# A change to a kernel

A Trainium2 kernel in raw Bass. Each change is traced through the code before it is run; then its result is given, and at the end why.

## The inputs

From the reference program:

~~~python
kernel_name = 'mk_metaformer_d1_conv_nhwc384_r4_dcdbd2'
~~~

The reference program's inputs, by name, type and shape:

~~~text
x: float32 [16, 56, 56, 96]
L0_conv_A: float32 [96, 96]
L0_conv_Bm: float32 [96, 96]
L0_conv_Cm: float32 [96, 96]
L0_conv_ln1_w: float32 [96]
L0_conv_ln1_b: float32 [96]
L0_conv_ln2_w: float32 [96]
L0_conv_ln2_b: float32 [96]
L0_conv_W1: float32 [96, 384]
L0_conv_b1: float32 [384]
L0_conv_W2: float32 [384, 96]
L0_conv_b2: float32 [96]
L0_ffn_gate_w: float32 [96, 4]
L0_ffn_gate_b: float32 [4]
L0_ffn_w1: float32 [4, 96, 384]
L0_ffn_b1: float32 [4, 384]
L0_ffn_w2: float32 [4, 384, 96]
L0_ffn_b2: float32 [4, 96]
~~~

## The kernel

This version passes the check below. Parts that the changes do not touch are left out, as marked.

~~~python
from contextlib import ExitStack
import concourse.bass as bass
from concourse import mybir
F32 = mybir.dt.float32
F32R = mybir.dt.float32r
I32 = mybir.dt.int32
U32 = mybir.dt.uint32
ALU = mybir.AluOpType
ACT = mybir.ActivationFunctionType
AX_X = mybir.AxisListType.X
P = 128
WIN = 7
TILES = WIN * WIN
SUBS = 8
C = 96
TOK = SUBS * P
BANK = 512
HALF_SUBS = SUBS // 2
HID = 384
KB = HID // P
EXPERTS = 4
N = TILES * TOK
# ... lines 23 to 25 left out
KR = C + 2
CG = C + EXPERTS
CGX = CG + EXPERTS
COL_X2, COL_BELOW, COL_T, COL_ID = 0, C, C + EXPERTS, 2 * C + EXPERTS
ROW = COL_ID + 1
PAIRS = ((0, 1), (0, 2), (0, 3), (1, 2), (1, 3), (2, 3))
TYPES = len(PAIRS)
BLK = BANK
BSUBS = BLK // P
BLOCKS = N // BLK + TYPES - 1
STRIDE = N + BLK
SPARE = TYPES * STRIDE
SPARE_BLOCKS = TYPES - 1
# ... lines 39 to 46 left out
ROW_RING = 3
UNITS = 2 * KB
# ... lines 49 to 51 left out
IN_RING = 4
# ... lines 53 to 56 left out
LN_R, LN_X, LN_T = 0, 1, 2
LN_SCALE = (1.0, 1.0 + EPS_1, 1.0)
LN_EPS = (EPS_1, EPS_C * EPS_1, EPS_T)
# ... lines 60 to 69 stand in the diff
    def take(self, pe, sem, value):
        if self.freed is not None:
            pe.wait_ge(*self.freed)
        self.freed = (sem, value)
def build_program(nc, x, x_chan, up_w, state_w, turned_w, mlp_down_w, down_w, gate_w, up_b, gate_b, down_b, ln_wb, out):
    ctx = ExitStack()
    def sb(name, shape, dt=F32):
        return ctx.enter_context(nc.sbuf_tensor(name, shape, dt))
    def ps(name, shape):
        return ctx.enter_context(nc.psum_tensor(name, shape, F32))
    def sem(name):
# ... lines 81 to 86 stand in the diff
        turn_ps = ps("turn_ps", [P, TOK])
        mix_ps = ps("mix_ps", [P, TOK])
        up_ps = ps("up_ps", [P, 2, BANK])
        y_ps = ps("y_ps", [P, BANK])
# ... lines 91 to 96 stand in the diff
        b_sc = sb("b_sc", [C, C])
        b_aug = sb("b_aug", [C + 1, CG])
# ... lines 99 to 101 left out
        a_aug = sb("a_aug", [C, CG])
# ... lines 103 to 111 left out
        ident = sb("ident", [P, P])
        earlier = sb("earlier", [P, P])
        earlier_r = sb("earlier_r", [P, P], F32R)
        ones_r = sb("ones_r", [P, P], F32R)
        ones = sb("ones", [P, P])
        neg_half = sb("neg_half", [P, 2, SUBS])
        euler = sb("euler", [P, BSUBS * EXPERTS])
        ids0 = sb("ids0", [P, SUBS])
# ... lines 120 to 126 stand in the diff
        x_in = sb("x_in", [P, X_RING, SUBS, C])
        x_raw_t = sb("x_raw_t", [C, XT_RING, TOK])
        rstd_t = sb("rstd_t", [C, TOK])
        x_t = sb("x_t", [C + 1, TOK])
        h_t = sb("h_t", [CG, TOK])
        xr_n = sb("xr_n", [P, SUBS, C])
        x_xr = sb("x_xr", [P, 2, SUBS, CG])
        y_hi = sb("y_hi", [KR, TOK], F32R)
        y_lo = sb("y_lo", [C, TOK], F32R)
        g = sb("g", [P, G_RING, BANK])
        y_sb = sb("y_sb", [CG, 2, BANK])
        rows = sb("rows", [P, ROW_RING, SUBS, ROW])
# ... lines 139 to 152 left out
        count = sb("count", [P, TYPES, SUBS], F32R)
        base = sb("base", [P, TYPES])
        offset = sb("offset", [P, TYPES])
# ... lines 156 to 158 left out
        found = sb("found", [P, TYPES])
        over = sb("over", [P, TYPES, N // BLK])
        n_blk = sb("n_blk", [P, TYPES + 1])
        last_blk = sb("last_blk", [P, TYPES + 1])
        first_blk = sb("first_blk", [P, TYPES + 1])
        nth = sb("nth", [P, TYPES + 1])
        mine = sb("mine", [P, TYPES + 1])
# ... lines 166 to 174 stand in the diff
        g_hi = sb("g_hi", [P, PART_RING, BANK], F32R)
        g_lo = sb("g_lo", [P, PART_RING, BANK], F32R)
        ex = sb("ex", [P, 2, BSUBS, EXPERTS])
        both = sb("both", [P, BSUBS, 2, EXPERTS])
        e_pair = sb("e_pair", [P, BSUBS, 2])
        sum_all = sb("sum_all", [P, BSUBS])
# ... lines 181 to 192 left out
        const_step = sem("const_step")
        ones_set = sem("ones_set")
        zeroed, rank_ones = sem("zeroed"), sem("rank_ones")
# ... lines 196 to 199 left out
        up_done, down_done, y_turned = sem("up_done"), sem("down_done"), sem("y_turned")
        ranked = sem("ranked")
        x_t_ok, h_t_ok, y_hi_ok = sem("x_t_ok"), sem("h_t_ok"), sem("y_hi_ok")
        gelu_done, y_copied, t_n_ok = sem("gelu_done"), sem("y_copied"), sem("t_n_ok")
# ... lines 204 to 206 left out
        shift_r_ok, shift_t_ok = sem("shift_r_ok"), sem("shift_t_ok")
        xr_n_ok, in_gate_ok, x_xr_ok = sem("xr_n_ok"), sem("in_gate_ok"), sem("x_xr_ok")
        xr_half_ok = sem("xr_half_ok")
        y_lo_ok, x2_ok = sem("y_lo_ok"), sem("x2_ok")
        gate_step, pos_step = sem("gate_step"), sem("pos_step")
        base_set, score_counted = sem("base_set"), sem("score_counted")
        var_ok = [sem(f"var_ok{k}") for k in range(3)]
# ... lines 214 to 221 stand in the diff
        rows_loaded = [sem(f"rows_loaded{i}") for i in range(IN_RING)]
        t_turned, t_hi_ok, t_lo_ok = sem("t_turned"), sem("t_hi_ok"), sem("t_lo_ok")
        up2_done, gelu2_done, hi_done, lo_done, down2_done = (
            sem(n) for n in ("up2_done", "gelu2_done", "hi_done", "lo_done", "down2_done"))
        y2_copied, y2_turned, ex_ok, weight_step, weight_ok, combined, idx_ok = (
            sem(n) for n in ("y2_copied", "y2_turned", "ex_ok", "weight_step", "weight_ok", "combined", "idx_ok"))
        stored = [sem(f"stored{i}") for i in range(OUT_RING)]
        block = ctx.enter_context(nc.Block())
        def f(ap):
            return ap.bitcast(F32)
        def half(h):
            return slice(h * BANK, (h + 1) * BANK)
        def sub(s):
# ... lines 235 to 240 stand in the diff
        def _(sp):
            def load_x(t):
                if t >= X_RING:
                    sp.wait_ge(x_xr_ok, t - X_RING + 1)
                sp.dma_start(x_in[:, t % X_RING, :, :].rearrange("p s c -> p (s c)"), x[t, :, :]).then_inc(
# ... lines 246 to 284 left out
            for i in range(SPARE_BLOCKS):
                at = SPARE + i * BLK
                sp.dma_start(sorted_rows[at:at + BLK, :].rearrange("(p s) c -> p (s c)", s=BSUBS),
                             pad_rows[:, :, :].rearrange("p s c -> p (s c)")).then_inc(spare_set, 16)
            for t in range(XT_RING, TILES):
                load_x_t(t)
                if t + X_RING - XT_RING < TILES:
                    load_x(t + X_RING - XT_RING)
# ... lines 293 to 318 stand in the diff
                at = expert_at(q)
                sp.dma_start(f(ew[:, q % EW_RING, 0:E_DHI]), expert_w[bass.ds(at, P), 0:E_DHI]).then_inc(ew_loaded[q % EW_RING], 16)
            def load_down(q):
                if q >= EW_RING:
                    sp.wait_ge(y2_copied, q - EW_RING + 1)
                at = expert_at(q)
# ... lines 325 to 331 left out
            load_rows(2)
            for b in range(1, BLOCKS):
# ... lines 334 to 339 stand in the diff
        def _(pool):
            pool.memset(ident[:, :], 0.0).then_inc(const_step, 1)
            pool.memset(ones[:, :], 1.0).then_inc(const_step, 1)
            pool.memset(neg_half[:, :, :], -0.5).then_inc(const_step, 1)
            pool.memset(euler[:, :], 2.718281828459045).then_inc(const_step, 1)
            pool.iota(ids0[:, :], pattern=[[1, SUBS]], base=0, channel_multiplier=SUBS,
                      allow_small_or_imprecise_dtypes=True).then_inc(const_step, 1)
            pool.memset(restart[:, :, :], 1.0).then_inc(const_step, 1)
            pool.iota(tau7[:, :], pattern=[[1, TYPES + 1]], base=0, channel_multiplier=0,
# ... lines 349 to 355 stand in the diff
            pool.memset(pad_rows[:, :, :], 0.0).then_inc(const_step, 1)
            pool.memset(vec[:, :, :], 0.0).then_inc(const_step, 1)
            pool.memset(beaten[:, :, :, :], 0.0).then_inc(const_step, 1)
            pool.wait_ge(const_step, 13)
            pool.affine_select(out=ident[:, :], in_=ident[:, :], compare_op=ALU.not_equal, fill=1.0,
                               base=0, pattern=[[-1, P]], channel_multiplier=1).then_inc(const_step, 1)
            pool.affine_select(out=earlier[:, :], in_=ones[:, :], compare_op=ALU.is_ge, fill=0.0,
                               base=-1, pattern=[[1, P]], channel_multiplier=-1).then_inc(const_step, 1)
            pool.memset(restart[:, :, 0:1], 0.0).then_inc(const_step, 1)
            pool.memset(pad_rows[:, :, COL_ID:ROW], NOWHERE).then_inc(const_step, 1)
            for k, (a, b) in enumerate(PAIRS):
                pool.memset(vec[:, 1, k:k + 1], float(P * a))
                ins = pool.memset(vec[:, 2, k:k + 1], float(P * b))
# ... lines 369 to 379 left out
            def rstd_of_x_and_t(t):
                which = slice(0 if tile(t) else 1, 2 if tile(t - 4) else 1)
                if tile(t):
                    pool.wait_ge(var_ok[LN_X], t + 1)
                if tile(t - 4):
                    pool.wait_ge(var_ok[LN_T], t - 3)
                if 2 <= t < TILES + 2:
                    pool.wait_ge(rstd_saved, 16 * (t - 1))
                if tile(t - 6):
                    pool.wait_ge(t_n_ok, t - 5)
                pool.tensor_tensor(rstd_xt[:, t % 2, which, :], var_eps[:, 1 + which.start:1 + which.stop, :],
                                   neg_half[:, which, :], ALU.pow).then_inc(rstd_xt_ok, 1)
            def scatter(t, subs):
                r = t % ROW_RING
                if subs[0] == 0:
                    pool.wait_ge(pos_step, POS_STEPS * (t + 1))
                    pool.wait_ge(t_n_ok, t + 1)
                    pool.tensor_scalar(rows[:, r, :, COL_ID], ids0[:, :], 1.0, float(t * TOK), ALU.mult, ALU.add).then_inc(id_ok, 1)
                    pool.wait_ge(id_ok, t + 1)
                for s in subs:
                    pool.indirect_dma_start(
                        out=sorted_rows[:, :], out_offset=bass.IndirectOffsetOnAxis(ap=pos[:, r, s:s + 1], axis=0),
                        in_=rows[:, r, s, :], in_offset=None).then_inc(scattered[r], 16)
            for p in periods():
# ... lines 404 to 413 left out
                if p == -3:
# ... lines 415 to 417 left out
                    pool.memset(f(y_hi[C:KR, :]), 1.0).then_inc(zeroed, 1)
                    pool.wait_ge(zeroed, 3)
            def powers(b):
                pool.wait_ge(rows_loaded[b % IN_RING], 16 * (b // IN_RING + 1))
                if b >= 2:
# ... lines 423 to 432 stand in the diff
                for s in range(BSUBS):
                    pool.indirect_dma_start(
                        out=out_rows, out_offset=bass.IndirectOffsetOnAxis(ap=idx[:, r, s:s + 1], axis=0),
                        in_=out_sb[:, r, s, :], in_offset=None, bounds_check=N - 1, oob_is_err=False).then_inc(stored[r], 16)
# ... lines 437 to 439 left out
        def _(act):
# ... lines 441 to 461 left out
            def normalise_xr(t, part):
# ... lines 463 to 465 left out
                        act.wait_ge(xr_turned, t)
                for s in range(part * HALF_SUBS, (part + 1) * HALF_SUBS):
# ... lines 468 to 479 stand in the diff
                if n >= G_RING:
                    act.wait_ge(down_done, n - G_RING + 1)
                act.activation(g[:, n % G_RING, :], up_ps[:, n % 2, :], ACT.Gelu).then_inc(gelu_done, 1)
            def copy_y(t, h):
                m = 2 * t + h
                act.wait_ge(down_done, KB * (m + 1))
                if m >= 2:
                    act.wait_ge(y_turned, m - 1)
# ... lines 488 to 493 stand in the diff
                    act.wait_ge(xr_turned, p + 1)
                    if p >= 1:
                        act.wait_ge(up_done, UNITS * p)
                    act.copy(y_hi[0:C, :], turn_ps[0:C, :]).then_inc(y_hi_ok, 1)
                if tile(r):
# ... lines 499 to 501 left out
                    act.copy(h_t[:, :], mix_ps[0:CG, :]).then_inc(h_t_ok, 1)
                if tile(p):
# ... lines 504 to 513 stand in the diff
                if tile(p):
                    gelu(p, 4)
# ... lines 516 to 531 left out
            def part_hi(n):
                act.wait_ge(gelu2_done, n + 1)
# ... lines 534 to 551 stand in the diff
            for b in range(BLOCKS):
                for u in range(UNITS):
                    n = UNITS * b + u
                    if n + AHEAD < UNITS * BLOCKS:
                        gelu2(n + AHEAD)
                    if u % KB == KB - 1:
                        copy_y2(n // KB)
                    if n + AHEAD < UNITS * BLOCKS:
# ... lines 560 to 565 stand in the diff
            dve.memset(c_aug[:, :], 0.0)
            dve.memset(b2_col[C:P, :], 0.0).then_inc(ones_set, 1)
# ... lines 568 to 594 left out
            def gate_columns():
# ... lines 596 to 599 left out
                dve.tensor_copy(b2_col[C:CG, 0:1], mix_ps[C:CG, BANK + (1 + KB) * EXPERTS:BANK + (1 + KB) * EXPERTS + 1])
                dve.tensor_copy(d_mlp[:, :, C:CG], mix_ps[:, BANK + EXPERTS:BANK + (1 + KB) * EXPERTS].rearrange(
                    "p (k e) -> p k e", k=KB)).then_inc(gate_sums, 1)
            def rank_weights():
                dve.wait_ge(const_step, CONSTS)
# ... lines 605 to 610 stand in the diff
                dve.tensor_tensor(b_lo[:, HID:], b_row[:, COL_E:], f(b_hi[:, HID:]), ALU.subtract).then_inc(later_prep, 1)
            def expert_up_lows():
                dve.wait_ge(act_prep, 1)
                dve.wait_ge(zeroed, 3)
                dve.tensor_tensor(w_lo[0:C, HID:], w_raw[:, COL_E:], f(w_hi[0:C, HID:]), ALU.subtract).then_inc(later_prep, 1)
# ... lines 616 to 618 left out
            def in_stats(k, t, src):
                for s in range(SUBS):
                    ins = dve.bn_stats(stats[:, k, s, :], src(s))
                ins.then_inc(stats_ok[k], 1)
            def variance(k, t, used):
                dve.wait_ge(stats_ok[k], t + 1)
                for s in range(SUBS):
                    ins = dve.bn_aggr(moment[:, k, s, :], stats[:, k, s, :])
                ins.then_inc(moment_ok[k], 1)
                dve.wait_ge(moment_ok[k], t + 1)
                if used[1] > 0:
                    dve.wait_ge(*used)
                dve.tensor_scalar(var_eps[:, k, :], moment[:, k, :, 1], LN_SCALE[k], LN_EPS[k], ALU.mult, ALU.add).then_inc(
                    var_ok[k], 1)
# ... lines 633 to 651 left out
            def shift_of_rows(t):
                if t >= 1:
                    dve.wait_ge(t_n_ok, t)
                dve.scalar_tensor_tensor(shift_t[:, :], in0=moment[:, LN_T, :, 0], scalar=-1.0,
                                         in1=rstd_xt[:, t % 2, 1, :], op0=ALU.mult, op1=ALU.mult).then_inc(shift_t_ok, 1)
# ... lines 657 to 664 left out
            def add_x2(t, h):
                m, s = 2 * t + h, slice(HALF_SUBS * h, HALF_SUBS * (h + 1))
                dve.wait_ge(y_turned, m + 1)
                if h == 0 and t >= ROW_RING:
                    dve.wait_ge(scattered[t % ROW_RING], 16 * SUBS * (t // ROW_RING))
                dve.wait_ge(x_xr_ok, t + 1)
                dve.tensor_tensor(rows[:, t % ROW_RING, s, COL_X2:COL_T], tok_y, x_xr[:, t % 2, s, :], ALU.add).then_inc(x2_ok, 1)
            def gate(t):
                def after(n):
                    dve.wait_ge(gate_step, GATE_STEPS * t + n)
# ... lines 675 to 698 left out
                for e in range(EXPERTS - 1):
                    n = EXPERTS - 1 - e
                    ins = dve.tensor_tensor(of_pair[:, k:k + n, :].rearrange("p k s -> p s k"), kept[:, :, e + 1:],
# ... lines 702 to 707 left out
                dve.tensor_tensor_scan(count[:, :, :].rearrange("p k s -> p (k s)"), restart[:, :, :].rearrange("p k s -> p (k s)"),
                                       of_pair[:, :, :].rearrange("p k s -> p (k s)"), 0.0, ALU.mult, ALU.add).then_inc(score_counted, 1)
            def positions(t):
                def after(n):
                    dve.wait_ge(pos_step, POS_STEPS * t + n)
# ... lines 713 to 721 stand in the diff
                dve.tensor_tensor(place[:, :, :], place[:, :, :], of_pair[:, :, :], ALU.mult).then_inc(pos_step, 1)
                after(3)
# ... lines 724 to 729 stand in the diff
                    dve.wait_ge(y_hi_ok, p + 1)
                    dve.tensor_tensor(y_lo[:, :], turn_ps[0:C, :], f(y_hi[0:C, :]), ALU.subtract).then_inc(y_lo_ok, 1)
                if tile(p - 1):
                    add_x2(p - 1, 1)
                    dve.wait_ge(x2_ok, 2 * p)
# ... lines 735 to 747 left out
                if tile(r):
                    dve.wait_ge(xr_summed, r + 1)
                    in_stats(LN_R, r, lambda s: mix_tok[:, s // HALF_SUBS, s % HALF_SUBS, 0:C])
# ... lines 751 to 760 stand in the diff
                    dve.wait_ge(rstd_xt_ok, p + 4)
                if tile(p + 3):
# ... lines 763 to 769 left out
                if p == 2:
                    expert_down_lows()
# ... lines 772 to 828 stand in the diff
                dve.tensor_reduce(sum_all[:, :], e, AX_X, ALU.add).then_inc(weight_step, 1)
                done(2)
                dve.tensor_reduce(e_pair[:, :, :], both[:, :, :, :], AX_X, ALU.add).then_inc(weight_step, 1)
                done(3)
                dve.tensor_reduce(sum_pair[:, :], e_pair[:, :, :], AX_X, ALU.add).then_inc(weight_step, 1)
# ... lines 834 to 845 left out
            def combine(q):
# ... lines 847 to 854 left out
                for s in range(BSUBS):
                    ins = dve.scalar_tensor_tensor(dst[:, s, :], in0=tok_ps[:, s * C:(s + 1) * C],
# ... lines 857 to 871 stand in the diff
                    if u == 1 and b >= 1:
                        combine(2 * b - 1)
# ... lines 874 to 877 left out
                        combine(2 * b)
                    if n + AHEAD < UNITS * BLOCKS:
# ... lines 880 to 885 stand in the diff
            turn, tok = Region(), Region()
            pe.wait_ge(first_loaded, 16 * FIRST_LOADS)
            pe.matmul(turn_ps[0:1, 0:C], ln_col[:, 1:2], w_raw[:, COL_B:COL_W1], start=True, stop=True)
            turn.take(pe, prep, 4)
            pe.matmul(turn_ps[0:1, BANK:BANK + HID], ln_col[:, 3:4], w_raw[:, COL_W1:COL_E],
# ... lines 891 to 930 left out
            def turn_y(t, h):
                m = 2 * t + h
                tok.take(pe, x2_ok, m + 1)
                pe.wait_ge(y_copied, m + 1)
                for s in range(HALF_SUBS):
                    ins = pe.transpose(tok_y[:, s, :], y_sb[:, m % 2, sub(s)], ident[0:CG, 0:CG])
                ins.then_inc(y_turned, 1)
# ... lines 938 to 946 left out
            def from_input(r):
# ... lines 948 to 950 left out
                for h in range(2):
                    ins = pe.matmul(mix_ps[0:CG, half(h)], b_aug[:, :], x_t[:, half(h)], start=(r == 0), stop=True)
                ins.then_inc(h_summed, 1)
            def sum_xr(r):
                pe.wait_ge(h_t_ok, r + 1)
# ... lines 956 to 961 stand in the diff
                    from_state(r)
                if tile(p - 1):
                    turn_y(p - 1, 1)
                if tile(r):
                    from_input(r)
                if tile(p):
# ... lines 968 to 979 stand in the diff
                    down(p, 0)
# ... lines 981 to 986 stand in the diff
                    down(p, 3)
                if p == -2:
                    gate_products()
                if tile(p):
                    turn_y(p, 0)
                    down(p, 4)
                    down(p, 5)
                if tile(r):
                    turn.take(pe, y_lo_ok, r + 1)
                    pe.wait_ge(xr_half_ok, r + 1)
# ... lines 997 to 1019 stand in the diff
                if n % UNITS == 0:
                    pe.wait_ge(t_lo_ok, b + 1)
                if k == 0:
                    pe.wait_ge(ew_loaded[(n // KB) % EW_RING], 16 * (n // KB // EW_RING + 1))
                if n >= UP_RING:
                    pe.wait_ge(gelu2_done, n - UP_RING + 1)
                t_hi, t_lo = y_hi[:, half(b % 2)], y_lo[:, half(b % 2)]
# ... lines 1027 to 1030 left out
            def down2(n):
# ... lines 1032 to 1042 left out
                pe.matmul(y2_bank(q), hi, g_lo[:, part, :], start=False, stop=(k == KB - 1)).then_inc(down2_done, 1)
            def turn_y2(q):
# ... lines 1045 to 1057 stand in the diff
                    if n + AHEAD < UNITS * BLOCKS:
                        up2(n + AHEAD)
                    down2(n)
                    if u == 0 and b + 1 < BLOCKS:
                        turn_t(b + 1)
                    if u == 1 and b >= 1:
# ... lines 1064 to 1069 stand in the diff
    import concourse.bacc as bacc
    from concourse.bass_utils import run_bass_kernel_spmd
# ... lines 1072 to 1101 left out
~~~

## The check

Each version is built for the chip and then run in the instruction-level simulator with its race detector on. The run must end, and the outputs must be finite and agree with the reference within bounds. A version can fail by a data race, a semaphore race, a deadlock, NaN or inf, wrong values, a read of memory that it has not written, or a refusal by the build. The simulator fills memory that was never written with NaN and refuses most reads of bytes that still belong to an earlier tile. The race detector takes semaphore waits and drains, with what follows from them, as order. Queue order serves between TensorE's matmuls and transposes, except in the row-tile case below; on another engine it does not order a compute instruction's write after an earlier compute instruction's read, whatever the distance. It also counts as data races, when nothing orders them, two engines on one PSUM bank and 32-partition quadrant, reads included; two matmuls from different row tiles of one tiling mode into one bank and quadrant; and two Pool instructions in which different Q7 cores both read or both write the same 16 partitions, the cores being counted from each operand's start partition. A wait on an engine's compute instruction covers its earlier compute instructions. Most reads of SBUF or PSUM bytes last written under another tensor's name are refused, padding included.

## Change 1, to the kernel above

~~~diff
--- before.py
+++ after.py
@@ -60,10 +60,16 @@
 FIRST_LOADS, GATE_LOADS, MLP_LOADS, LATER_LOADS = 4, 4, 3, 2
 GATE_SUMS = 4
 CONSTS = 21
+KNOWN = TILES - 6
+SOON = 48
+SECOND_AT = 14
+assert SOON <= ((KNOWN + 1) * TOK - TYPES * (BLK - 1)) // BLK
+LIST_STEPS, TAKEN_STEPS = 15, 2
+LEFT = HALF_SUBS + 2 * SUBS
 def tile(t):
     return 0 <= t < TILES
 def periods():
-    return range(-3, TILES + 3)
+    return range(-3, TILES)
 class Region:
     def __init__(self):
         self.freed = None
@@ -81,6 +87,8 @@
         return ctx.enter_context(nc.semaphore(name))
     sorted_rows = nc.dram_tensor("sorted_rows", (SPARE + SPARE_BLOCKS * BLK, ROW), F32, kind="Internal").ap()
     rstd_rows = nc.dram_tensor("rstd_rows", (TILES, TOK), F32, kind="Internal").ap()
+    block_list = nc.dram_tensor("block_list", (BLOCKS, 3), I32, kind="Internal").ap()
+    pair_list = nc.dram_tensor("pair_list", (BLOCKS, 2 * EXPERTS), F32, kind="Internal").ap()
     expert_w = nc.dram_tensor("expert_w", (EXPERTS * P, EW), F32, kind="Internal").ap()
     out_rows = out.rearrange("t p (s c) -> (t p s) c", c=C)
     with ctx:
@@ -91,6 +99,7 @@
         tok_ps = ps("tok_ps", [P, BANK])
         mix_tok = mix_ps[:, :].rearrange("p (b n) -> p b n", b=2)[:, :, 0:HALF_SUBS * CGX].rearrange(
             "p b (s c) -> p b s c", s=HALF_SUBS)
+        rank_ps = tok_ps[:, HALF_SUBS * CG:HALF_SUBS * CG + 2 * TYPES]
         tok_y = tok_ps[:, 0:HALF_SUBS * CG].rearrange("p (s c) -> p s c", s=HALF_SUBS)
         w_raw = sb("w_raw", [C, WCOLS])
         w_sc = sb("w_sc", [C, COL_E])
@@ -120,7 +129,7 @@
         restart = sb("restart", [P, TYPES, SUBS])
         tau7 = sb("tau7", [P, TYPES + 1])
         steps512 = sb("steps512", [P, TYPES, N // BLK])
-        part_no = sb("part_no", [P, 1])
+        part_no = sb("part_no", [P, 2])
         expert_cols = sb("expert_cols", [P, EXPERTS])
         vec = sb("vec", [P, 3, TYPES + 1])
         pad_rows = sb("pad_rows", [P, BSUBS, ROW])
@@ -166,9 +175,13 @@
         picked = sb("picked", [P, 3, TYPES + 1])
         blk = sb("blk", [P, 3])
         pair_1h = sb("pair_1h", [P, 2, EXPERTS])
-        spread = sb("spread", [P, BLOCKS + 1, 2 * EXPERTS])
-        pair_of = sb("pair_of", [P, BLOCKS + 1, 2, EXPERTS])
-        table = sb("table", [1, 3 * P], I32)
+        blk_i = sb("blk_i", [P, 3], I32)
+        rest = sb("rest", [P, TYPES + 1])
+        shifted = sb("shifted", [P, TYPES + 1])
+        first_soon = sb("first_soon", [P, TYPES + 1])
+        taken = sb("taken", [P, TYPES + 1])
+        pair_of = sb("pair_of", [P, BLOCKS, 2, EXPERTS])
+        table = sb("table", [1, 3 * BLOCKS], I32)
         pad_at = sb("pad_at", [1, TYPES], I32)
         ew = sb("ew", [P, EW_RING, EW_PITCH], F32R)
         rows2 = sb("rows2", [P, IN_RING, BSUBS, ROW])
@@ -214,8 +227,8 @@
         rstd_r_ok, rstd_xt_ok = sem("rstd_r_ok"), sem("rstd_xt_ok")
         id_ok = sem("id_ok")
         scattered = [sem(f"scattered{i}") for i in range(ROW_RING)]
-        table_step, table_turned, table_ok, pairs_spread, pair_ok = (
-            sem(n) for n in ("table_step", "table_turned", "table_ok", "pairs_spread", "pair_ok"))
+        list_step, pads_placed, list_saved, list_loaded, pairs_loaded = (
+            sem(n) for n in ("list_step", "pads_placed", "list_saved", "list_loaded", "pairs_loaded"))
         spare_set, padded = sem("spare_set"), sem("padded")
         ew_loaded = [sem(f"ew_loaded{i}") for i in range(EW_RING)]
         dw_loaded = [sem(f"dw_loaded{i}") for i in range(EW_RING)]
@@ -235,6 +248,8 @@
             return slice(s * P, (s + 1) * P)
         def up_bank(n):
             return (turn_ps[:, half(0)], turn_ps[:, half(1)], up_ps[:, 0, :], up_ps[:, 1, :])[n % UP_RING]
+        def t_bank(b):
+            return mix_ps[0:C, half(1)] if b == 0 else y_ps[0:C, :]
         def y2_bank(q):
             return mix_ps[0:C, half(q % 2)]
         @block.sync
@@ -293,26 +308,43 @@
                 turn_rstd(t)
                 if t == X_RING + 1:
                     save_experts()
-            sp.wait_ge(table_ok, 2)
-            for k in range(TYPES):
-                at = sp.value_load(pad_at[0:1, k:k + 1], min_val=0, max_val=SPARE - BLK)
-                sp.dma_start(sorted_rows[bass.ds(at, BLK), :].rearrange("(p s) c -> p (s c)", s=BSUBS),
-                             pad_rows[:, :, :].rearrange("p s c -> p (s c)")).then_inc(padded, 16)
+            def send_list(run):
+                blocks = slice(0, SOON) if run == 0 else slice(SOON, BLOCKS)
+                sp.wait_ge(list_step, run * (LIST_STEPS + TAKEN_STEPS) + LIST_STEPS)
+                sp.dma_start(block_list[blocks, :], blk_i[blocks, :]).then_inc(list_saved, 16)
+                sp.dma_start(pair_list[blocks, :], pair_1h[blocks, :, :].rearrange("p a e -> p (a e)")).then_inc(list_saved, 16)
+                sp.wait_ge(list_saved, 32 * (run + 1))
+                sp.dma_start(table[0:1, 3 * blocks.start:3 * blocks.stop],
+                             block_list[blocks, :].rearrange("(o b) i -> o (b i)", o=1)).then_inc(list_loaded, 16)
+                sp.dma_start(pair_of[:, blocks, :, :].rearrange("p b a e -> p (b a e)"),
+                             pair_list[blocks, :].rearrange("(o b) i -> o (b i)", o=1).to_broadcast(
+                                 [P, (blocks.stop - blocks.start) * 2 * EXPERTS])).then_inc(pairs_loaded, 16)
+                sp.wait_ge(list_loaded, 16 * (run + 1))
+            def write_pads():
+                sp.wait_ge(pads_placed, 1)
+                for k in range(TYPES):
+                    at = sp.value_load(pad_at[0:1, k:k + 1], min_val=0, max_val=SPARE - BLK)
+                    sp.dma_start(sorted_rows[bass.ds(at, BLK), :].rearrange("(p s) c -> p (s c)", s=BSUBS),
+                                 pad_rows[:, :, :].rearrange("p s c -> p (s c)")).then_inc(padded, 16)
+            def all_rows_there():
+                sp.wait_ge(spare_set, 16 * SPARE_BLOCKS)
+                sp.wait_ge(padded, 16 * TYPES)
+                for i in range(ROW_RING):
+                    sp.wait_ge(scattered[i], 16 * SUBS * len(range(i, TILES, ROW_RING)))
+            send_list(0)
             sp.wait_ge(expert_saved, 16 * 5 * EXPERTS)
-            sp.wait_ge(spare_set, 16 * SPARE_BLOCKS)
-            sp.wait_ge(padded, 16 * TYPES)
             for i in range(ROW_RING):
-                sp.wait_ge(scattered[i], 16 * SUBS * len(range(i, TILES, ROW_RING)))
+                sp.wait_ge(scattered[i], 16 * SUBS * len(range(i, KNOWN + 1, ROW_RING)))
             def load_rows(b):
                 if b >= IN_RING:
                     sp.wait_ge(combined, 2 * (b - IN_RING) + 2)
-                at = sp.value_load(table[0:1, b:b + 1], min_val=0, max_val=SPARE + (SPARE_BLOCKS - 1) * BLK)
+                at = sp.value_load(table[0:1, 3 * b:3 * b + 1], min_val=0, max_val=SPARE + (SPARE_BLOCKS - 1) * BLK)
                 sp.dma_start(rows2[:, b % IN_RING, :, :].rearrange("p s c -> p (s c)"),
                              sorted_rows[bass.ds(at, BLK), :].rearrange("(p s) c -> p (s c)", s=BSUBS)).then_inc(
                                  rows_loaded[b % IN_RING], 16)
             def expert_at(q):
                 b, i = q // 2, q % 2
-                return sp.value_load(table[0:1, (1 + i) * P + b:(1 + i) * P + b + 1], min_val=0, max_val=(EXPERTS - 1) * P)
+                return sp.value_load(table[0:1, 3 * b + 1 + i:3 * b + 2 + i], min_val=0, max_val=(EXPERTS - 1) * P)
             def load_up(q):
                 if q >= EW_RING:
                     sp.wait_ge(up2_done, KB * (q - EW_RING + 1))
@@ -334,6 +366,11 @@
                 for q in (2 * b, 2 * b + 1):
                     load_up(q)
                     load_down(q)
+                if b == SECOND_AT:
+                    write_pads()
+                    send_list(1)
+                if b + 2 == SOON:
+                    all_rows_there()
                 if b + 2 < BLOCKS:
                     load_rows(b + 2)
         @block.gpsimd
@@ -349,7 +386,7 @@
                       allow_small_or_imprecise_dtypes=True).then_inc(const_step, 1)
             pool.iota(steps512[:, :, :], pattern=[[0, TYPES], [BLK, N // BLK]], base=0, channel_multiplier=0,
                       allow_small_or_imprecise_dtypes=True).then_inc(const_step, 1)
-            pool.iota(part_no[:, :], pattern=[[1, 1]], base=0, channel_multiplier=1,
+            pool.iota(part_no[:, :], pattern=[[-SOON, 2]], base=0, channel_multiplier=1,
                       allow_small_or_imprecise_dtypes=True).then_inc(const_step, 1)
             pool.iota(expert_cols[:, :], pattern=[[P, EXPERTS]], base=0, channel_multiplier=0,
                       allow_small_or_imprecise_dtypes=True).then_inc(const_step, 1)
@@ -423,10 +460,21 @@
                     pool.wait_ge(weight_step, 6 * (b - 2) + 2)
                 pool.tensor_tensor(ex[:, b % 2, :, :], euler[:, :].rearrange("p (s e) -> p s e", s=BSUBS),
                                    rows2[:, b % IN_RING, :, COL_BELOW:COL_T], ALU.pow).then_inc(ex_ok, 1)
+            def left_scatter(i):
+                if i < HALF_SUBS:
+                    scatter(TILES - 3, range(HALF_SUBS + i, HALF_SUBS + i + 1))
+                elif i < HALF_SUBS + SUBS:
+                    scatter(TILES - 2, range(i - HALF_SUBS, i - HALF_SUBS + 1))
+                else:
+                    scatter(TILES - 1, range(i - HALF_SUBS - SUBS, i - HALF_SUBS - SUBS + 1))
             powers(0)
             for b in range(BLOCKS):
                 if b + 1 < BLOCKS:
                     powers(b + 1)
+                if b == 1:
+                    rstd_of_x_and_t(TILES + 3)
+                if b % 2 == 0 and b // 2 < LEFT:
+                    left_scatter(b // 2)
                 r = b % OUT_RING
                 pool.wait_ge(idx_ok, b + 1)
                 pool.wait_ge(combined, 2 * b + 2)
@@ -468,12 +516,14 @@
                     ins = act.activation(xr_n[:, s, :], mix_tok[:, s // HALF_SUBS, s % HALF_SUBS, 0:C], ACT.Identity,
                                          scale=rstd_r[:, t % 2, s:s + 1], bias=shift_r[:, s:s + 1])
                 ins.then_inc(xr_n_ok if part == 1 else xr_half_ok, 1)
-            def normalise_rows(t):
-                act.wait_ge(shift_t_ok, t + 1)
-                for s in range(SUBS):
+            def normalise_rows(t, subs):
+                if subs[0] == 0:
+                    act.wait_ge(shift_t_ok, t + 1)
+                for s in subs:
                     ins = act.activation(rows[:, t % ROW_RING, s, COL_T:COL_ID], rows[:, t % ROW_RING, s, COL_X2:COL_BELOW], ACT.Identity,
                                          scale=rstd_xt[:, t % 2, 1, s:s + 1], bias=shift_t[:, s:s + 1])
-                ins.then_inc(t_n_ok, 1)
+                if subs[-1] == SUBS - 1:
+                    ins.then_inc(t_n_ok, 1)
             def gelu(t, u):
                 n = UNITS * t + u
                 act.wait_ge(up_done, n + 1)
@@ -488,6 +538,13 @@
                 if m == 0:
                     act.wait_ge(gate_sums, GATE_SUMS)
                 act.activation(y_sb[:, m % 2, :], y_ps[0:CG, :], ACT.Identity, bias=b2_col[0:CG, 0:1]).then_inc(y_copied, 1)
+            def t_hi(b):
+                act.wait_ge(t_turned, b + 1)
+                if b == 0:
+                    act.wait_ge(up_done, UNITS * (TILES - 1) + KB)
+                if b >= 2:
+                    act.wait_ge(up2_done, UNITS * (b - 1))
+                act.copy(y_hi[0:C, half(b % 2)], t_bank(b)).then_inc(t_hi_ok, 1)
             for p in periods():
                 r = p + 1
                 if tile(p):
@@ -504,10 +561,13 @@
                     gelu(p, 0)
                     gelu(p, 1)
                 if tile(p - 2):
-                    normalise_rows(p - 2)
+                    normalise_rows(p - 2, range(SUBS))
                 if tile(p):
                     gelu(p, 2)
                     gelu(p, 3)
+                if p == TILES - 1:
+                    t_hi(0)
+                if tile(p):
                     copy_y(p, 0)
                 if tile(r):
                     normalise_xr(r, 0)
@@ -534,18 +594,14 @@
                 if n >= PART_RING:
                     act.wait_ge(down2_done, n - PART_RING + 1)
                 act.copy(g_hi[:, n % PART_RING, :], g[:, n % G_RING, :]).then_inc(hi_done, 1)
-            def t_hi(b):
-                act.wait_ge(t_turned, b + 1)
-                if b >= 2:
-                    act.wait_ge(up2_done, UNITS * (b - 1))
-                act.copy(y_hi[0:C, half(b % 2)], y_ps[0:C, :]).then_inc(t_hi_ok, 1)
             def copy_y2(q):
                 act.wait_ge(down2_done, KB * (q + 1))
-                if q >= 2:
+                if q < 2:
+                    act.wait_ge(y_turned, 2 * TILES)
+                else:
                     act.wait_ge(y2_turned, q - 1)
                 act.activation(y_sb[0:C, q % 2, :], y2_bank(q), ACT.Identity,
                                bias=f(ew[0:C, q % EW_RING, E_B2:E_B2 + 1])).then_inc(y2_copied, 1)
-            t_hi(0)
             for n in range(AHEAD):
                 gelu2(n)
                 part_hi(n)
@@ -560,6 +616,10 @@
                         part_hi(n + AHEAD)
                     if u == 0 and b + 1 < BLOCKS:
                         t_hi(b + 1)
+                    if u == 2 and 1 <= b <= 4:
+                        normalise_rows(TILES - 2, range(2 * (b - 1), 2 * b))
+                    if u == 2 and 7 <= b <= 10:
+                        normalise_rows(TILES - 1, range(2 * (b - 7), 2 * (b - 6)))
         @block.vector
         def _(dve):
             dve.memset(a_aug[:, C:CG], 0.0)
@@ -605,6 +665,8 @@
                 dve.tensor_copy(earlier_r[:, :], earlier[:, :]).then_inc(rank_ones, 1)
                 dve.tensor_copy(ones_r[:, :], ones[:, :]).then_inc(rank_ones, 1)
                 dve.tensor_copy(vec[:, 0, :], tau7[:, :])
+                dve.memset(n_blk[:, TYPES:], float(BLOCKS))
+                dve.memset(taken[:, :], 0.0)
             def expert_biases():
                 dve.tensor_copy(b_hi[:, HID:], b_row[:, COL_E:]).then_inc(later_prep, 1)
                 dve.wait_ge(later_prep, 1)
@@ -713,9 +775,9 @@
                 dve.wait_ge(ranked, t + 1)
                 if t >= 1:
                     dve.wait_ge(base_set, t)
-                dve.tensor_tensor(offset[:, :], tok_ps[:, 0:TYPES], base[:, :], ALU.add).then_inc(pos_step, 1)
+                dve.tensor_tensor(offset[:, :], rank_ps[:, 0:TYPES], base[:, :], ALU.add).then_inc(pos_step, 1)
                 after(1)
-                dve.tensor_tensor(base[:, :], tok_ps[:, TYPES:2 * TYPES], base[:, :], ALU.add).then_inc(base_set, 1)
+                dve.tensor_tensor(base[:, :], rank_ps[:, TYPES:2 * TYPES], base[:, :], ALU.add).then_inc(base_set, 1)
                 dve.tensor_tensor(place[:, :, :], f(count[:, :, :]), offset[:, :].unsqueeze(2).to_broadcast([P, TYPES, SUBS]),
                                   ALU.add).then_inc(pos_step, 1)
                 after(2)
@@ -724,6 +786,56 @@
                 dve.tensor_reduce(place_sum[:, :], place[:, :, :].rearrange("p k s -> p s k"), AX_X, ALU.add).then_inc(pos_step, 1)
                 after(4)
                 dve.tensor_copy(pos[:, t % ROW_RING, :], place_sum[:, :]).then_inc(pos_step, 1)
+            def wide(ap, shape):
+                return ap.to_broadcast(shape)
+            def list_blocks(run):
+                def after(n):
+                    dve.wait_ge(list_step, run * (LIST_STEPS + TAKEN_STEPS) + n)
+                dve.tensor_tensor(found[:, :], base[:, :], tau7[:, 0:TYPES], ALU.subtract).then_inc(list_step, 1)
+                after(1)
+                dve.scalar_tensor_tensor(over[:, :, :], in0=wide(found[:, :].unsqueeze(2), [P, TYPES, N // BLK]),
+                                         scalar=float(2 - BLK if run == 0 else 1), in1=steps512[:, :, :], op0=ALU.add,
+                                         op1=ALU.is_gt).then_inc(list_step, 1)
+                after(2)
+                dve.tensor_reduce(n_blk[:, 0:TYPES], over[:, :, :], AX_X, ALU.add).then_inc(list_step, 1)
+                after(3)
+                dve.tensor_tensor(rest[:, :], n_blk[:, :], taken[:, :], ALU.subtract).then_inc(list_step, 1)
+                after(4)
+                dve.tensor_tensor_scan(last_blk[:, :], ones[:, 0:TYPES + 1], rest[:, :], 0.0, ALU.mult, ALU.add).then_inc(list_step, 1)
+                after(5)
+                dve.tensor_tensor(first_blk[:, :], last_blk[:, :], rest[:, :], ALU.subtract).then_inc(list_step, 1)
+                after(6)
+                dve.tensor_scalar(nth[:, :], first_blk[:, :], -1.0, part_no[:, run:run + 1], ALU.mult, ALU.add).then_inc(list_step, 1)
+                after(7)
+                dve.tensor_tensor(mine[:, :], nth[:, :], rest[:, :], ALU.is_lt).then_inc(list_step, 1)
+                after(8)
+                dve.scalar_tensor_tensor(mine[:, :], in0=nth[:, :], scalar=0.0, in1=mine[:, :], op0=ALU.is_ge,
+                                         op1=ALU.mult).then_inc(list_step, 1)
+                dve.tensor_tensor(shifted[:, :], nth[:, :], taken[:, :], ALU.add).then_inc(list_step, 1)
+                after(10)
+                dve.scalar_tensor_tensor(vec[:, 0, :], in0=shifted[:, :], scalar=float(BLK), in1=tau7[:, :], op0=ALU.mult,
+                                         op1=ALU.add).then_inc(list_step, 1)
+                after(11)
+                dve.tensor_tensor(picked[:, :, :], vec[:, :, :], wide(mine[:, :].unsqueeze(1), [P, 3, TYPES + 1]),
+                                  ALU.mult).then_inc(list_step, 1)
+                after(12)
+                dve.tensor_reduce(blk[:, :], picked[:, :, :], AX_X, ALU.add).then_inc(list_step, 1)
+                after(13)
+                if run == 1:
+                    dve.wait_ge(list_saved, 32)
+                dve.tensor_copy(blk_i[:, :], blk[:, :]).then_inc(list_step, 1)
+                dve.tensor_tensor(pair_1h[:, :, :], wide(expert_cols[:, :].unsqueeze(1), [P, 2, EXPERTS]),
+                                  wide(blk[:, 1:3].unsqueeze(2), [P, 2, EXPERTS]), ALU.is_equal).then_inc(list_step, 1)
+                if run == 0:
+                    dve.tensor_scalar(first_soon[:, :], first_blk[:, :], float(SOON), None, ALU.min).then_inc(list_step, 1)
+                    after(16)
+                    dve.scalar_tensor_tensor(taken[:, :], in0=last_blk[:, :], scalar=float(SOON), in1=first_soon[:, :],
+                                             op0=ALU.min, op1=ALU.subtract).then_inc(list_step, 1)
+                else:
+                    dve.tensor_scalar(pad_at[:, :], base[0:1, :], 1.0, None, ALU.add).then_inc(pads_placed, 1)
+            def t_lo(b):
+                dve.wait_ge(t_hi_ok, b + 1)
+                dve.tensor_tensor(y_lo[:, half(b % 2)], t_bank(b), f(y_hi[0:C, half(b % 2)]), ALU.subtract).then_inc(t_lo_ok, 1)
             for p in periods():
                 r = p + 1
                 if tile(p):
@@ -751,10 +863,15 @@
                     variance(LN_R, r, (rstd_r_ok, r))
                     take_xr(r)
                     shift_of_r(r)
+                if p == KNOWN + 3:
+                    dve.wait_ge(base_set, KNOWN + 1)
+                    list_blocks(0)
                 if tile(p - 2):
                     positions(p - 2)
                 if tile(p + 2):
                     scale_x(p + 2)
+                if p == TILES - 1:
+                    t_lo(0)
                 if tile(p):
                     add_x2(p, 0)
                 if tile(p + 3) or tile(p - 1):
@@ -772,57 +889,15 @@
                 if tile(p - 1):
                     shift_of_rows(p - 1)
                     gate(p - 1)
-            def after(n):
-                dve.wait_ge(table_step, n)
-            def wide(ap, shape):
-                return ap.to_broadcast(shape)
-            dve.wait_ge(base_set, TILES)
-            dve.wait_ge(const_step, CONSTS)
-            dve.memset(n_blk[:, TYPES:], float(BLOCKS))
-            dve.tensor_tensor(found[:, :], base[:, :], tau7[:, 0:TYPES], ALU.subtract).then_inc(table_step, 1)
-            dve.tensor_scalar(pad_at[:, :], base[0:1, :], 1.0, None, ALU.add).then_inc(table_ok, 1)
-            after(1)
-            dve.scalar_tensor_tensor(over[:, :, :], in0=wide(found[:, :].unsqueeze(2), [P, TYPES, N // BLK]), scalar=1.0,
-                                     in1=steps512[:, :, :], op0=ALU.add, op1=ALU.is_gt).then_inc(table_step, 1)
-            after(2)
-            dve.tensor_reduce(n_blk[:, 0:TYPES], over[:, :, :], AX_X, ALU.add).then_inc(table_step, 1)
-            after(3)
-            dve.tensor_tensor_scan(last_blk[:, :], ones[:, 0:TYPES + 1], n_blk[:, :], 0.0, ALU.mult, ALU.add).then_inc(table_step, 1)
-            after(4)
-            dve.tensor_tensor(first_blk[:, :], last_blk[:, :], n_blk[:, :], ALU.subtract).then_inc(table_step, 1)
-            after(5)
-            dve.tensor_scalar(nth[:, :], first_blk[:, :], -1.0, part_no[:, 0:1], ALU.mult, ALU.add).then_inc(table_step, 1)
-            after(6)
-            dve.tensor_tensor(mine[:, :], nth[:, :], n_blk[:, :], ALU.is_lt).then_inc(table_step, 1)
-            after(7)
-            dve.scalar_tensor_tensor(mine[:, :], in0=nth[:, :], scalar=0.0, in1=mine[:, :], op0=ALU.is_ge,
-                                     op1=ALU.mult).then_inc(table_step, 1)
-            dve.scalar_tensor_tensor(vec[:, 0, :], in0=nth[:, :], scalar=float(BLK), in1=tau7[:, :], op0=ALU.mult,
-                                     op1=ALU.add).then_inc(table_step, 1)
-            after(9)
-            dve.tensor_tensor(picked[:, :, :], vec[:, :, :], wide(mine[:, :].unsqueeze(1), [P, 3, TYPES + 1]),
-                              ALU.mult).then_inc(table_step, 1)
-            after(10)
-            dve.tensor_reduce(blk[:, :], picked[:, :, :], AX_X, ALU.add).then_inc(table_step, 1)
-            dve.wait_ge(table_turned, 1)
-            dve.tensor_copy(table[:, :], turn_ps[0:1, 0:3 * P]).then_inc(table_ok, 1)
-            dve.tensor_tensor(pair_1h[:, :, :], wide(expert_cols[:, :].unsqueeze(1), [P, 2, EXPERTS]),
-                              wide(blk[:, 1:3].unsqueeze(2), [P, 2, EXPERTS]), ALU.is_equal).then_inc(table_step, 1)
-            after(12)
-            dve.tensor_tensor(spread[:, :, :], wide(ident[:, 0:BLOCKS + 1].unsqueeze(2), [P, BLOCKS + 1, 2 * EXPERTS]),
-                              wide(pair_1h[:, :, :].rearrange("p a e -> p (a e)").unsqueeze(1), [P, BLOCKS + 1, 2 * EXPERTS]),
-                              ALU.mult).then_inc(table_step, 1)
             def part_lo(n):
                 dve.wait_ge(hi_done, n + 1)
                 dve.tensor_tensor(g_lo[:, n % PART_RING, :], g[:, n % G_RING, :], f(g_hi[:, n % PART_RING, :]),
                                   ALU.subtract).then_inc(lo_done, 1)
-            def t_lo(b):
-                dve.wait_ge(t_hi_ok, b + 1)
-                dve.tensor_tensor(y_lo[:, half(b % 2)], y_ps[0:C, :], f(y_hi[0:C, half(b % 2)]), ALU.subtract).then_inc(t_lo_ok, 1)
             def weights(b):
                 def done(n):
                     dve.wait_ge(weight_step, 6 * b + n)
                 e = ex[:, b % 2, :, :]
+                dve.wait_ge(pairs_loaded, 16 if b < SOON else 32)
                 dve.wait_ge(ex_ok, b + 1)
                 dve.tensor_tensor(both[:, :, :, :], wide(e.unsqueeze(2), [P, BSUBS, 2, EXPERTS]),
                                   wide(pair_of[:, b, :, :].unsqueeze(1), [P, BSUBS, 2, EXPERTS]), ALU.mult).then_inc(weight_step, 1)
@@ -857,15 +932,9 @@
                                                    scalar=weight[:, b % 2, s, i:i + 1], in1=src[:, s, :],
                                                    op0=ALU.mult, op1=ALU.add)
                 ins.then_inc(combined, 1)
-            dve.wait_ge(pairs_spread, 1)
-            dve.tensor_copy(pair_of[:, :, :, :].rearrange("p b a e -> p (b a e)")[:, 0:(BLOCKS + 1) * EXPERTS],
-                            mix_ps[:, 0:(BLOCKS + 1) * EXPERTS]).then_inc(pair_ok, 1)
-            dve.tensor_copy(pair_of[:, :, :, :].rearrange("p b a e -> p (b a e)")[:, (BLOCKS + 1) * EXPERTS:],
-                            mix_ps[:, BANK:BANK + (BLOCKS + 1) * EXPERTS]).then_inc(pair_ok, 1)
-            t_lo(0)
+            add_x2(TILES - 1, 1)
             for n in range(AHEAD):
                 part_lo(n)
-            dve.wait_ge(pair_ok, 2)
             for b in range(BLOCKS):
                 for u in range(UNITS):
                     n = UNITS * b + u
@@ -880,6 +949,22 @@
                         part_lo(n + AHEAD)
                     if u == 0 and b + 1 < BLOCKS:
                         t_lo(b + 1)
+                    if u == 5 and b == 0:
+                        t = TILES - 1
+                        dve.wait_ge(x2_ok, 2 * TILES)
+                        in_stats(LN_T, t, lambda s: rows[:, t % ROW_RING, s, COL_X2:COL_BELOW])
+                        variance(LN_T, t, (rstd_xt_ok, t + 4))
+                    if u == 5 and b == 1:
+                        positions(TILES - 2)
+                    if u == 5 and b == 6:
+                        dve.wait_ge(rstd_xt_ok, TILES + 4)
+                        shift_of_rows(TILES - 1)
+                        gate(TILES - 1)
+                    if u == 5 and b == 8:
+                        positions(TILES - 1)
+                    if u == 5 and b == 10:
+                        dve.wait_ge(base_set, TILES)
+                        list_blocks(1)
             combine(2 * BLOCKS - 1)
         @block.tensor
         def _(pe):
@@ -956,6 +1041,25 @@
                 for s in range(SUBS):
                     ins = pe.matmul(mix_tok[:, s // HALF_SUBS, s % HALF_SUBS, :], h_t[:, sub(s)], c_aug[:, :], start=True, stop=True)
                 ins.then_inc(xr_summed, 1)
+            def turn_t(b):
+                pe.wait_ge(rows_loaded[b % IN_RING], 16 * (b // IN_RING + 1))
+                if b == 0:
+                    pe.wait_ge(x_xr_ok, TILES)
+                else:
+                    pe.wait_ge(t_lo_ok, b)
+                if b == 1:
+                    pe.wait_ge(y_copied, 2 * TILES)
+                for s in range(BSUBS):
+                    ins = pe.transpose(t_bank(b)[:, sub(s)], rows2[:, b % IN_RING, s, COL_T:COL_ID], ident[:, :])
+                ins.then_inc(t_turned, 1)
+            def rank_tile(t):
+                if t == 0:
+                    pe.wait_ge(rank_ones, 2)
+                else:
+                    pe.wait_ge(base_set, t)
+                pe.wait_ge(score_counted, t + 1)
+                pe.matmul(rank_ps[:, 0:TYPES], earlier_r[:, :], count[:, :, SUBS - 1], start=True, stop=True)
+                pe.matmul(rank_ps[:, TYPES:2 * TYPES], ones_r[:, :], count[:, :, SUBS - 1], start=True, stop=True).then_inc(ranked, 1)
             for p in periods():
                 r = p + 1
                 if tile(r):
@@ -968,12 +1072,7 @@
                     up(p, 0)
                     up(p, 1)
                 if tile(p - 2):
-                    tok.take(pe, base_set, p - 1)
-                    pe.wait_ge(rank_ones, 2)
-                    pe.wait_ge(score_counted, p - 1)
-                    pe.matmul(tok_ps[:, 0:TYPES], earlier_r[:, :], count[:, :, SUBS - 1], start=True, stop=True)
-                    pe.matmul(tok_ps[:, TYPES:2 * TYPES], ones_r[:, :], count[:, :, SUBS - 1], start=True, stop=True).then_inc(
-                        ranked, 1)
+                    rank_tile(p - 2)
                 if tile(r):
                     sum_xr(r)
                 if tile(p):
@@ -981,6 +1080,9 @@
                     up(p, 2)
                     down(p, 1)
                     up(p, 3)
+                if p == TILES - 1:
+                    turn_t(0)
+                if tile(p):
                     down(p, 2)
                     up(p, 4)
                     up(p, 5)
@@ -997,23 +1099,6 @@
                     to_channels(xr_n, 0)
                     pe.wait_ge(xr_n_ok, r + 1)
                     to_channels(xr_n, 1).then_inc(xr_turned, 1)
-            pe.wait_ge(table_step, 11)
-            turn.take(pe, table_ok, 2)
-            for i in range(3):
-                ins = pe.transpose(turn_ps[0:1, sub(i)], blk[:, i:i + 1], ident[:, :])
-            ins.then_inc(table_turned, 1)
-            pe.wait_ge(table_step, 13)
-            each = spread[:, :, :].rearrange("p b e -> p (b e)")
-            n = (BLOCKS + 1) * EXPERTS
-            pe.matmul(mix_ps[:, 0:n], ones[:, :], each[:, 0:n], start=True, stop=True)
-            pe.matmul(mix_ps[:, BANK:BANK + n], ones[:, :], each[:, n:], start=True, stop=True).then_inc(pairs_spread, 1)
-            def turn_t(b):
-                pe.wait_ge(rows_loaded[b % IN_RING], 16 * (b // IN_RING + 1))
-                if b >= 1:
-                    pe.wait_ge(t_lo_ok, b)
-                for s in range(BSUBS):
-                    ins = pe.transpose(y_ps[0:C, sub(s)], rows2[:, b % IN_RING, s, COL_T:COL_ID], ident[:, :])
-                ins.then_inc(t_turned, 1)
             def up2(n):
                 b, i, k = n // UNITS, (n % UNITS) // KB, n % KB
                 w = ew[:, (2 * b + i) % EW_RING, :]
@@ -1045,13 +1130,15 @@
                 pe.wait_ge(y2_copied, q + 1)
                 if q >= 1:
                     pe.wait_ge(combined, q)
+                else:
+                    pe.wait_ge(x2_ok, 2 * TILES)
                 for s in range(BSUBS):
                     ins = pe.transpose(tok_ps[:, s * C:(s + 1) * C], y_sb[0:C, q % 2, sub(s)], ident[0:C, 0:C])
                 ins.then_inc(y2_turned, 1)
-            turn_t(0)
             for n in range(AHEAD):
                 up2(n)
-            pe.wait_ge(pair_ok, 2)
+                if n == 1:
+                    turn_y(TILES - 1, 1)
             for b in range(BLOCKS):
                 for u in range(UNITS):
                     n = UNITS * b + u
@@ -1064,6 +1151,10 @@
                         turn_y2(2 * b - 1)
                     if u == 3:
                         turn_y2(2 * b)
+                    if u == 4 and b == 0:
+                        rank_tile(TILES - 2)
+                    if u == 4 and b == 7:
+                        rank_tile(TILES - 1)
             turn_y2(2 * BLOCKS - 1)
 def kernel(**inputs):
     import numpy as np
~~~

### Trace

Step 1. Hunks in order.
- Constants: KNOWN=43, SOON=48, SECOND_AT=14, LIST_STEPS=15, TAKEN_STEPS=2, LEFT=20. `periods()` ends at p=48 instead of 51.
- DRAM `block_list`, `pair_list`. `rank_ps` is `tok_ps` columns 400..411.
- `part_no` gets two columns. New SBUF `blk_i`, `rest`, `shifted`, `first_soon`, `taken`. `pair_of` and `table` are resized, `spread` goes.
- Semaphores `list_step`, `pads_placed`, `list_saved`, `list_loaded`, `pairs_loaded`.
- `t_bank`: `mix_ps` half 1 for b=0, else `y_ps`.
- SP: `send_list`, `write_pads`, `all_rows_there`; new table indices.
- Pool: iota step -SOON, `left_scatter`, late `rstd_of_x_and_t(52)`.
- ACT: `normalise_rows` takes subs, `t_hi(0)` at p=48, `copy_y2` waits `y_turned`.
- DVE: `list_blocks`, `rank_ps` reads, tile 47/48 work inside the block loop, `t_lo(0)` at p=48.
- PE: `turn_t`, `rank_tile` without `tok.take`, table transposes removed, `rank_tile` at b=0 and b=7, `turn_y(48,1)` during the prologue.

Step 2. List arithmetic. BLOCKS=98+5=103. The assert reads 48 <= (44*1024-3066)//512 = 82 and holds. Since `pad_at` is base+1, `found` is count-1. Run 0 tests count-511 > 512j, which gives floor(count/512), whole blocks only. Run 1 tests count > 512j, a ceiling. For the spare type `taken` = min(last,48)-min(first,48) = 0. Run 1 subtracts 48 from the partition number and adds `taken` back in `shifted`. Block numbers come out consistent.

Step 3. Do the `list_step` counts agree? found 1, over 2, n_blk 3, rest 4, last 5, first 6, nth 7, mine 8 and 9, shifted 10, vec 11, picked 12, blk 13, blk_i 14, pair_1h 15, first_soon 16, taken 17. SP waits 15, then 17+15=32. Run 1 rewrites `blk_i` and `pair_1h` only after `dve.wait_ge(list_saved, 32)`, when both reading DMAs have landed. The counts agree.

Step 4. Can blocks be read before they are scattered? At p=46 `list_blocks(0)` stands before `positions(44)`, so base covers tiles 0..43. SP waits for 15, 15 and 14 tiles on the three rings. Could tile 45 on ring 0 help reach 1920 early? `add_x2(45,0)` itself waits `scattered[0]` at 128*15, so tile 45's scatters come after tile 42's have landed; rings 1 and 2 work alike for tiles 46 and 44. Whole blocks do not overlap later rows. Before `load_rows(48)`, at b=46, `all_rows_there()` waits for everything, and Pool issues its last left scatter at b=38.

Step 5. The tail. `rstd_of_x_and_t(52)` waits `var_ok[LN_T]` 49, supplied at DVE b=0, and `t_n_ok` 47, supplied at ACT p=48. It brings `rstd_xt_ok` to 53 = TILES+4, which DVE awaits at b=6. Does `bn_aggr` for tile 48 overwrite `moment` under `shift_of_rows(47)`? `dve.wait_ge(x2_ok, 2 * TILES)` waits on a later DVE instruction and covers that read. `shift_of_rows(48)` needs `t_n_ok` 48, which ACT gives at b=4. No cycle appears.

Step 6. `turn_t(0)` writes `mix_ps` half 1 after `pe.wait_ge(x_xr_ok, TILES)`. `t_hi(0)` writes y_hi half 0 after `up_done` 6*48+3, so the three units on that half have read it. `t_lo(0)` follows `t_hi_ok`. These hold.

Step 7. The `tok_ps` bank in the periods. The old rank code had `tok.take(pe, base_set, p - 1)`, which did two things: it waited for the preceding DVE read (`x2_ok` 2p) and made the next `turn_y` wait for `base_set`. The new `rank_tile(t)` waits only for `base_set` t (at t=0 for `rank_ones` 2 instead) and `score_counted` t+1. Columns 400..411 are disjoint from `tok_y` 0..399, but `tok_ps` is [P, 512] fp32, exactly one 2 KiB bank. The Trainium skill's PSUM page says engines must be kept apart by bank and quadrant, whatever the address, disjoint columns included.

Step 8. Is there another order? Take p=10. PE: `turn_y(9,1)`, from_input(11), up(10,0), up(10,1), `rank_tile(8)`. DVE in period 10: y_lo, then `add_x2(9,1)` reading `tok_y`. `score_counted` 9 comes from `gate(8)`, at the end of DVE period 9, before `add_x2(9,1)`. `base_set` 8 comes from `positions(7)`, also period 9. `y_lo_ok` 11, if up waits for it, also precedes `add_x2(9,1)`. So the rank matmul and the `add_x2(9,1)` read have no printed order. The waits inside `from_input` and `up` are left out, though their operands need nothing that DVE makes after that read.

Step 9. The other direction at p=10: `turn_y(10,0)` now waits on `x2_ok` 20 and `y_copied` 21. DVE's `positions(8)` reads `rank_ps` after `add_x2(9,1)`, so `x2_ok` 20 does not cover it. `y_copied` 21 depends on ACT work fed by the earlier `shift_of_r`. PE can write the bank while DVE reads it.

Step 10. The block loop, as a cross-check. At b=0, u=3 PE issues `turn_y2(0)`; DVE `combine(0)` then reads `tok_ps`. At u=4 PE issues `rank_tile(47)`, which waits `base_set` 47 and `score_counted` 48, both from period 48. `down2(4)` needs `lo_done` 5, issued at DVE trip 4-AHEAD; AHEAD and the trip of `combine(2*b)` are left out. AHEAD must exceed 1, since `if n == 1` carries `turn_y(48,1)`. AHEAD=2 with combine at u=2, for one, would cover it.
Even then, `positions(47)` at DVE n=11 reads `rank_ps`, while `turn_y2(3)` at PE n=13 waits `combined` 3, met by `combine(2)` before that read. `lo_done` 14 is issued at trip 13-AHEAD, at most 11, and within trip 11 before the read. That pair stays open too.

Step 11. Weighing. List arithmetic, counts, DRAM order and tail dependencies close. The shared `tok_ps` bank does not: PE rank writes and y transposes are unordered with DVE `add_x2` and `positions` reads, from the first periods that have both (p=2). The race detector should meet this before any later effect. The remaining doubt is an order in the left-out waits. The forecast is a data race on that PSUM bank.

Verdict before the run: it fails with a data race (chance of passing: 14 in 100).

### Result

The version failed with a data race.

~~~text
PsumBankConflict: PSUM bank conflict (core 0): PE WRITE(tok_ps) and the earlier DVE READ(tok_ps) both use PSUM bank 7, partitions 0-31, and nothing orders them: the earlier instruction is DVE instruction #226 and engine PE is only synchronized with DVE instructions through #225.
Prior Instruction I-19716 : DVE TensorTensor wait:S[x_xr_ok]>=2 out=[dt.float32@rows_set+2364:[[4728, 128], [197, 4], [1, 100]]] in=[dt.float32@tok_ps_set:[[512, 128], [1, 400]], dt.float32@x_xr_set+1200:[[1600, 128], [1, 400]]] op=AluOpType.add  update:S[x2_ok]++1
Current Instruction I-30113 :  PE Matmult wait:S[score_counted]>=1 out=[dt.float32@tok_ps_set+400:[[512, 128], [1, 6]]] in=[dt.float32r@count_set+7:[[48, 128], [8, 6]], dt.float32r@earlier_r_set:[[128, 128], [1, 128]]] start_tensor_calc=True stop_tensor_calc=True tile_size=(128, 128) tile_position=(0, 0) 
~~~

## Trying a fix

Steps 7 to 10 found this fault. The message's DVE #226 is `add_x2(1, 1)`, reading `tok_y`; the current matmul is `rank_tile(0)`. PE knows DVE only through #225. The same slip stands at `rank_tile(47)` and `rank_tile(48)`, where `turn_y2` calls separate each write from its `positions` read.

~~~diff
--- before.py
+++ after.py
@@ -1054,4 +1054,5 @@
                 ins.then_inc(t_turned, 1)
             def rank_tile(t):
+                tok.take(pe, base_set, t + 1)
                 if t == 0:
                     pe.wait_ge(rank_ones, 2)
@@ -1133,4 +1134,8 @@
                 else:
                     pe.wait_ge(x2_ok, 2 * TILES)
+                if q == 3:
+                    pe.wait_ge(base_set, TILES - 1)
+                if q == 17:
+                    pe.wait_ge(base_set, TILES)
                 for s in range(BSUBS):
                     ins = pe.transpose(tok_ps[:, s * C:(s + 1) * C], y_sb[0:C, q % 2, sub(s)], ident[0:C, 0:C])
@@ -1152,7 +1157,9 @@
                     if u == 3:
                         turn_y2(2 * b)
-                    if u == 4 and b == 0:
+                    if u == 4 and b == 1:
+                        pe.wait_ge(combined, 2 * b + 1)
                         rank_tile(TILES - 2)
-                    if u == 4 and b == 7:
+                    if u == 4 and b == 8:
+                        pe.wait_ge(combined, 2 * b + 1)
                         rank_tile(TILES - 1)
             turn_y2(2 * BLOCKS - 1)
~~~

In the periods `tok.take` again orders both directions. In the block loop each rank write now waits for `combine(2)` or `combine(16)`, and `turn_y2(3)` or `turn_y2(17)` waits for the matching `positions`, which DVE issues at `u == 5` of the same block. No `turn_y2` falls between, so no cycle shows. The left-out trip of `combine(2 * b)` and a second fault hidden by the early stop are the remaining risks. Chance of passing: 66 in 100.

The patched version passed the check.

The pass confirms that the added order satisfies the check for the periods and both tail ranks together; no run tested either place alone, and the patched version was not run on a chip. The patch cures the fault. It gives up the overlap of rank matmuls with `tok_y` reads and moves the two tail ranks one block later. The old `base_set` t wait beside the new `take` is now redundant. No other place to mend shows in the printed lines.

## Why change 1 failed

The rule stands in the check's text and on the Trainium skill's page on PSUM: two engines are kept apart by bank and quadrant, reads included, whatever the columns. Before the change, `tok.take(pe, base_set, p - 1)` protected these lines in both directions, and ranks 47 and 48 were still made in the periods. By that page a chip is exposed too: an overlap raises `PSUM_COLLISION`, and colliding reads mostly return wrong data. How often these accesses would overlap is not run.

The trace in hindsight. The forecast was right. Steps 7 and 8 decided it, and step 11 named p=2, the reported period. Step 8 rested partly on left-out waits in `from_input` and `up`; the message settles that none covers the read. The reverse pair of step 9 and the tail pairs of step 10 are not shown by the failing run; step 10 also leaned on the unprinted AHEAD and the trip of `combine(2 * b)`. The patched version orders both places: `freed` is `base_set` again in the periods, and each tail rank has a `combined` wait before it and a `base_set` wait in the next `turn_y2`.

To carry over. When a change moves an operand to unused columns of a PSUM bank, or drops a wait that guarded the bank, check every other engine's access to that whole bank and quadrant for an order that semaphore waits or drains make, in both directions.
